# A change to a kernel

A Trainium2 kernel in raw Bass. Each change is traced through the code before it is run; then its result is given, and at the end why.

## The inputs

The reference program's inputs, by name, type and shape:

~~~text
x: float32 [32, 100, 512]
ctx_512: float32 [32, 361, 128]
L0_attn_wq: float32 [512, 16, 128]
L0_attn_wk: float32 [512, 16, 128]
L0_attn_wv: float32 [512, 16, 128]
L0_attn_wo: float32 [16, 128, 512]
L0_attn_q_scale: float32 [128]
L0_attn_k_scale: float32 [128]
L0_xattn_Wq: float32 [512, 512]
L0_xattn_Wkv_expand: float32 [1024, 128]
L0_xattn_Wout: float32 [512, 512]
L0_ffn_Wg: float32 [1408, 512]
L0_ffn_Wu: float32 [1408, 512]
L0_ffn_Wd: float32 [512, 1408]
L0_ffn_Wr: float32 [8, 512]
L0_ffn_Ag: float32 [8, 16, 512]
L0_ffn_Bg: float32 [8, 1408, 16]
L0_ffn_Au: float32 [8, 16, 512]
L0_ffn_Bu: float32 [8, 1408, 16]
L0_ffn_Ad: float32 [8, 16, 1408]
L0_ffn_Bd: float32 [8, 512, 16]
~~~

## The kernel

This version passes the check below. Parts that the changes do not touch are left out, as marked.

~~~python
from contextlib import ExitStack
import numpy as np
import concourse.bass as bass
from concourse import mybir
ALU = mybir.AluOpType
ACT = mybir.ActivationFunctionType
AX = mybir.AxisListType
F32 = mybir.dt.float32
F16 = mybir.dt.float16
BF16 = mybir.dt.bfloat16
P = 128
S = 100
E = 512
KC = E // P
H = 16
D = 128
HG = 4
NHG = H // HG
GB = 5
TILES = 25
# ... lines 21 to 23 left out
ROWS = 112
# ... lines 25 to 29 left out
FC = F // P
NE = 8
R = 16
L = 128
CD = E // H
# ... lines 35 to 37 left out
MEM = 53208
def tiles_of(nb):
    n = -(-nb * S // P)
    assert nb * S % n == 0
    return n, nb * S // n
# ... lines 43 to 58 left out
def decoder_layer(nc, x, wq, wk, wv, wo, q_scale, k_scale, ctxT_in, cwq, cwkv_in, cwo, wg, wu, wd,
                  ag, au, ad, bg, bu, bd, wr, x1, out):
    NB = x.shape[0] // S
    FULL, REST = NB // GB, NB % GB
    NT, TM = tiles_of(GB)
    GS = GB * S
    STEPS, ALL = NHG * NB, NHG * TILES
    assert NB * S == TILES * P and NB == 32
    with ExitStack() as ctx:
# ... lines 68 to 72 left out
        class Cut:
            def __init__(self, at):
                self.at = at
            def __call__(self, shape, dt=F32):
                n = int(np.prod(shape))
                words = n if dt == F32 else (n + 1) // 2
                ap = mem[:, self.at:self.at + words]
                self.at += words
                assert self.at <= MEM, self.at
                if dt != F32:
                    ap = ap.bitcast(dt)
                names = "abcd"[:len(shape)]
                sizes = {k: v for k, v in zip(names, shape)}
                return ap.rearrange(f"p ({' '.join(names)}) -> p {' '.join(names)}", **sizes)
        cut = Cut(0)
        ident = cut([P])
        ident16 = cut([P], BF16)
        mask = cut([HG, S], BF16)
# ... lines 91 to 105 left out
        cut = Cut(w0_at)
# ... lines 107 to 110 left out
        ag_hi, ag_lo = cut([KC, P], F16), cut([KC, P], F16)
        au_hi, au_lo = cut([KC, P], F16), cut([KC, P], F16)
# ... lines 113 to 123 left out
        cut = Cut(stages_at)
# ... lines 125 to 131 left out
        assert cut.at <= w1_at
        cut = Cut(w1_at)
# ... lines 134 to 139 left out
        shared_end = cut.at
        coT_hi, coT_lo = cut([KC, GS], F16), cut([KC, GS], F16)
        nrm = Cut(cut.at)([NT, E])
# ... lines 143 to 153 stand in the diff
        spread = Cut(cut.at)([NT, 4, NE, R])
        gb = cut([GS])
        ub = cut([GS])
# ... lines 157 to 160 left out
        tmp = cut([4, GS])
        cut = Cut(a_rest)
        xr = cut([3, E])
        probs = cut([HG, S])
        assert cut.at <= hb_at
        cut = Cut(hb_at)
        stage_b = Cut(cut.at)([2, 2048])
        cut = Cut(cut.at + -cut.at % 8)
        pT = cut([2, 2 * HG, ROWS], F16)
        p_split = cut([2, 2, HG, D], F16)
        assert cut.at <= hb_at + 2048
        cut = Cut(hb_at + 2048)
        xin = cut([3, E])
        cut = Cut(hb_at + 4096)
        cut = Cut(cut.at + -cut.at % 8)
# ... lines 176 to 191 left out
        mx = cut([HG])
        den = cut([HG])
        rden = cut([HG])
        ps = ctx.enter_context(nc.psum_tensor("ps", [P, 8, 512], F32))
        ps_v, ps_s, ps_w, ps_o = (ps[:, b, :] for b in range(4, 8))
        names = ("ident0 ident half scales qks wld0 wld1 whi wlo xin0 xin1 xin2 bst mv var rstd xn lnT xhi "
                 "xlo qp kp sqq sqk ss ms rr qf khi klo qhi qlo qkT0 qkT1 vp ve vb0 vb1 s mx sub exp den rden "
# ... lines 199 to 205 stand in the diff
        block = ctx.enter_context(nc.Block())
        FIRST_STEP = projected_step(0) - 4
        def turned_tile(n):
# ... lines 209 to 251 left out
        def fills_b(n):
            return sum(slot_b(k) == slot_b(n) for k in range(n + 1))
        def before_b(n):
            return max([k for k in range(n) if slot_b(k) == slot_b(n)], default=-1)
        def b_pieces_split(n):
            return [k for k, at in enumerate(B_SPLIT) if at == n]
        def b_pieces_loaded(n):
            return [k for k, at in enumerate(B_SPLIT) if at - 1 == n]
        def over_groups(eng, group):
            with eng.Fori(0, FULL - 1) as g:
                group(g, GB, GB)
            group(FULL - 1, GB, REST)
            if REST:
# ... lines 265 to 278 stand in the diff
            return [t for t in range(nt) if -(-(t + 1) * tm // S) <= nb - 1]
        w_src = [w.rearrange("(c p) n -> p c n", p=P) for w in (wq, wk, wv)]
        wo_src = wo.rearrange("(h d) n -> d h n", d=D)
# ... lines 282 to 285 left out
        def piece(k, hi):
# ... lines 287 to 291 left out
        B_PIECES = []
# ... lines 293 to 321 left out
        def beside_first(b):
            return range(len(B_PIECES))[B_IN_A + 2 * b:B_IN_A + 2 * b + 2]
        LINKS = 18
        @block.sync
        def _(sp):
# ... lines 327 to 337 left out
            def load_piece_b(n):
                src, chunks, width, _ = B_PIECES[n]
# ... lines 340 to 423 left out
            def layer(g, nb, nxt):
                nt, tm = tiles_of(nb)
                t0 = sp.snap(g * GS) if nxt == GB else g * GS
                b0 = sp.snap(g * GB) if nxt == GB else g * GB
                if nxt:
                    ahead, keys = rows_of(x1[GS:, :], t0, nxt), keys_of(b0, nxt, GB)
                    sp.wait_ge(c["v"], g * GB + nb)
                    load_keys(keys, nxt)
                    sp.wait_ge(c["moved"], g + 1)
                    sp.wait_ge(c["yn"], g * 2 * NT + 2 * nt)
                    load_rows(yn, ahead, nxt, "yn_in")
                    sp.wait_ge(c["lnT"], (g + 1) * 2 * NT + tiles_of(nxt)[0])
                    load_rows(yn, ahead, nxt, "y")
                sp.wait_ge(c["add"], g * NT + nt)
                b0 = sp.snap(g * GB) if nxt == GB else g * GB
                sp.dma_start(rows_of(out, b0 * S, nb), y[0:tm, 0:nt, :]).then_inc(c["out"], 16)
# ... lines 440 to 448 left out
        def _(pool):
# ... lines 450 to 452 left out
            pool.affine_select(out=ident[:, :], in_=ident[:, :], compare_op=ALU.not_equal, fill=1.0,
                               base=0, pattern=[[-1, P]], channel_multiplier=1).then_inc(s["ident"], 1)
# ... lines 455 to 459 left out
            pool.affine_select(out=ident16[:, :], in_=ident16[:, :], compare_op=ALU.not_equal,
                               fill=1.0, base=0, pattern=[[-1, P]],
                               channel_multiplier=1).then_inc(c["mask"], 1)
            pool.affine_select(out=mask[0:S, :, :], in_=mask[0:S, :, :], compare_op=ALU.is_ge,
                               fill=-1e30, base=0, pattern=[[0, HG], [-1, S]],
                               channel_multiplier=1).then_inc(c["mask"], 1)
# ... lines 466 to 473 left out
            def norm(n):
                pool.wait_ge(s["rden"], n + 1)
                pool.tensor_tensor(probs[0:S, :, :], probs[0:S, :, :],
                                   rden[0:S, :].unsqueeze(2).to_broadcast([S, HG, S]),
                                   ALU.mult).then_inc(s["norm"], 1)
            def probs_lo(n):
                pool.wait_ge(s["phi"], n + 1)
                pool.tensor_tensor(p_split[0:S, n % 2, 1, :, 0:S], probs[0:S, :, :],
                                   p_split[0:S, n % 2, 0, :, 0:S], ALU.subtract).then_inc(s["plo"], 1)
# ... lines 483 to 500 left out
            def layer(g, nb, nxt):
                gs = nb * S
                for j in range(FC):
                    for i in range(3):
                        if i == 0:
                            pool.wait_ge(c["sg0"], g * FC + j + 1)
                            pool.wait_ge(c["ub"], g * FC + j + 1)
                        else:
                            pool.wait_ge(c["sgs"], g * 2 * FC + 2 * j + i)
                            pool.wait_ge(c["us"], g * 2 * FC + 2 * j + i)
                        if j:
                            pool.wait_ge(c["hlo"], g * 3 * FC + 3 * (j - 1) + i + 1)
                        pool.tensor_tensor(hh[:, i, 0:gs], gate[:, i, 0:gs],
                                           ub[:, 0:gs] if i == 0 else up[:, i - 1, 0:gs],
                                           ALU.mult).then_inc(c["h"], 1)
                    if nxt and j == LN_STATS_CHUNK:
                        nt, tm = tiles_of(nxt)
                        power(0, nt, tm, (g + 1) * (NT + 1) + 1)
                if nxt:
# ... lines 520 to 531 stand in the diff
                    pool.wait_ge(c["out"], g * 16)
                pool.wait_ge(c["x2"], g * NT + nt)
                pool.tensor_tensor(y[0:tm, 0:nt, :], yn[0:tm, 0:nt, :],
# ... lines 535 to 541 stand in the diff
                act.wait_ge(s[f"wld{k % 2}"], 16 * (k // 2 + 1))
                if k >= 8:
                    act.wait_ge(s["w"], TILES * (k // 4 - 1))
                act.activation(piece(k, True), stages[:, k % 2, :, :], ACT.Copy,
                               scale=W_SCALE).then_inc(s["whi"], 1)
            def split_b_hi(n):
# ... lines 548 to 551 left out
                elif n == 6:
# ... lines 553 to 559 left out
                elif n == 15:
                    act.wait_ge(s["vp"], ALL)
                    act.wait_ge(s["kp"], ALL)
                else:
                    act.wait_ge(s["w"], ALL)
# ... lines 565 to 570 left out
            def rows_hi(u):
                act.wait_ge(s["lnT"], u + 1)
                act.activation(xT_hi[:, :, u * P:(u + 1) * P],
                               bank("rows", u).rearrange("p (c t) -> p c t", c=KC),
                               ACT.Copy).then_inc(s["xhi"], 1)
# ... lines 576 to 610 left out
            def take_o_hi(n):
# ... lines 612 to 619 left out
                op.then_inc(s["ohi"], 1)
# ... lines 621 to 639 left out
            def row_hi(count, t, tm, bank):
                act.wait_ge(c["lnT"], count + t + 1)
                act.activation(yT_hi[:, :, t * tm:(t + 1) * tm],
                               ps[:, bank, 0:KC * tm].rearrange("p (c t) -> p c t", c=KC),
                               ACT.Copy).then_inc(c["lnhi"], 1)
            def cross_attention(g, nb, last_nb):
# ... lines 646 to 649 left out
                for b in range(nb):
                    act.wait_ge(c["v"], g * GB + b + 1)
                    act.activation(cv[0:S, b, :], ps[0:S, 2 + b % 2, :], ACT.Copy,
                                   scale=CV_SCALE).then_inc(c["ve"], 1)
                if last_nb:
                    act.wait_ge(c["dsum"], g)
                    act.activation(d_hi[:, 0:last_nb * S], tmp[:, 0, 0:last_nb * S],
                                   ACT.Copy).then_inc(c["dhi"], 1)
                for m in range(KC):
                    act.wait_ge(c["qp"], g * KC + m + 1)
# ... lines 660 to 687 stand in the diff
                nt, tm = tiles_of(nb)
                gs = nb * S
                act.wait_ge(c["top"], g + 1)
                act.activation(rt["p"][0:tm, 0:nt, :], rt["p"][0:tm, 0:nt, :],
                               ACT.Exp).then_inc(c["rexp"], 1)
                for k in range(4):
                    act.wait_ge(c["mT"], g * 4 + k + 1)
                    act.activation(msk[:, k, 0:gs], ps[:, 2 + k % 2, 0:gs],
                                   ACT.Copy).then_inc(c["mTe"], 1)
                for i in range(4):
                    act.wait_ge(c["am"], g * 4 + i + 1)
                    act.activation(am_hi[:, i, 0:gs], tmp[:, i, 0:gs], ACT.Copy).then_inc(c["ahi"], 1)
                def half_h(i, jj):
# ... lines 701 to 703 left out
                    act.activation(hb_hi[:, jj, 0:gs] if i == 0 else hs_hi[:, i - 1, 0:gs],
                                   hh[:, i, 0:gs], ACT.Copy).then_inc(c["hhi"], 1)
                for j in range(FC):
                    act.wait_ge(c["base"], g * 2 * FC + 2 * j + 1)
                    if j:
                        act.wait_ge(c["gs"], g * 2 * FC + 2 * j)
                    act.activation(gb[:, 0:gs], ps[:, 0, 0:gs], ACT.Copy).then_inc(c["gb"], 1)
# ... lines 711 to 717 left out
                    act.wait_ge(c["base"], g * 2 * FC + 2 * j + 2)
# ... lines 719 to 731 left out
                else:
                    act.wait_ge(c["dsum"], g + 1)
                    act.activation(d_hi[:, 0:gs], tmp[:, 0, 0:gs], ACT.Copy).then_inc(c["dhi"], 1)
# ... lines 735 to 737 left out
        def _(dve):
# ... lines 739 to 743 left out
            def split_b_lo(n):
                _, _, _, parts = B_PIECES[n]
                dve.wait_ge(c["whi"], n + 1)
                for hi, lo, a, b in parts:
                    src = stage_b[:, slot_b(n), a:b]
                    if len(hi.shape) == 3:
                        src = src.rearrange("p (c n) -> p c n", c=hi.shape[1])
                    op = dve.scalar_tensor_tensor(out=lo, in0=src, scalar=W_SCALE, in1=hi,
                                                  op0=ALU.mult, op1=ALU.subtract)
                op.then_inc(c["wlo"], 1)
# ... lines 754 to 805 left out
            def subtract_max(n):
                sc = ps_s[0:S, 0:HG * S].rearrange("p (h t) -> p h t", h=HG)
                dve.wait_ge(s["s"], n + 1)
                dve.tensor_reduce(mx[0:S, :], sc, AX.X, ALU.max).then_inc(s["mx"], 1)
# ... lines 810 to 862 left out
            def row_lo(count, t, tm, bank):
                dve.wait_ge(c["lnhi"], count + t + 1)
                dve.tensor_tensor(yT_lo[:, :, t * tm:(t + 1) * tm],
                                  ps[:, bank, 0:KC * tm].rearrange("p (c t) -> p c t", c=KC),
                                  yT_hi[:, :, t * tm:(t + 1) * tm], ALU.subtract).then_inc(c["lnlo"], 1)
# ... lines 868 to 875 left out
            for n in range(FIRST_STEP, STEPS + 3):
# ... lines 877 to 887 left out
                if n == -4:
                    dve.wait_ge(s["scales"], 32)
                    dve.tensor_tensor(qks[:, :], qf[:, 0, :], qf[:, 1, :],
                                      ALU.mult).then_inc(s["qks"], 1)
# ... lines 892 to 906 left out
                for k in b_pieces_split(n):
                    split_b_lo(k)
                for u in projected_at(n):
                    sum_squares(u, 0)
                if n == B_STATS:
                    first_stats(0, GB)
                if n == B_NORM:
                    first_rows(0, GB)
            def add_out(g, t, tm):
# ... lines 916 to 922 stand in the diff
                dve.wait_ge(c["ad"], g * FC + FC)
                for i in range(2):
                    dve.scalar_tensor_tensor(out=tmp[:, i, 0:gs], in0=ps[:, 6 + i, 0:gs],
                                             scalar=LORA / W_SCALE, in1=msk[:, 2 + i, 0:gs],
                                             op0=ALU.mult, op1=ALU.mult).then_inc(c["dt"], 1)
                dve.wait_ge(c["dt"], g * 2 + 2)
                dve.tensor_tensor(tmp[:, 0, 0:gs], tmp[:, 0, 0:gs], tmp[:, 1, 0:gs],
                                  ALU.add).then_inc(c["dsum"], 1)
                dve.wait_ge(c["dhi"], g + 1)
                dve.tensor_tensor(d_lo[:, 0:gs], tmp[:, 0, 0:gs], d_hi[:, 0:gs],
                                  ALU.subtract).then_inc(c["dlo"], 1)
            def cross_attention(g, nb, last_nb):
                nt, tm = tiles_of(nb)
                gs = nb * S
                for t in range(min(nt, 2)):
                    row_lo(g * 2 * NT, t, tm, t)
                for m in range(KC):
                    dve.wait_ge(c["ck"], g * KC + m + 1)
                    dve.tensor_copy(ckT[:, m, 0:gs], ps[:, 2 + m, 0:gs]).then_inc(c["cke"], 1)
                for t in range(2, nt):
# ... lines 943 to 972 stand in the diff
                                             scalar=1 / (CV_SCALE * W_SCALE), in1=yn[0:tm, t, :],
                                             op0=ALU.mult, op1=ALU.add).then_inc(c["x2"], 1)
                    dve.wait_ge(c["x2"], g * NT + t + 1)
# ... lines 976 to 1016 stand in the diff
                dve.wait_ge(c["rl"], g + 1)
                chain = [g * LINKS]
                def link(ins):
# ... lines 1020 to 1022 left out
                def wide(name):
                    return col[name][0:tm, 0:nt].unsqueeze(2).to_broadcast([tm, nt, NE])
                dve.wait_ge(c["rank"], NE)
                lg, p, a, z = (rt[n][0:tm, 0:nt, :] for n in "lpab")
                link(dve.tensor_scalar(lg, ps[0:tm, 6, 0:nt * NE].rearrange("p (t e) -> p t e", e=NE),
                                       1 / (X_SCALE * W_SCALE), None, ALU.mult))
                link(dve.tensor_reduce(col["m"][0:tm, 0:nt], lg, AX.X, ALU.max))
                dve.tensor_tensor(p, lg, wide("m"), ALU.subtract).then_inc(c["top"], 1)
# ... lines 1031 to 1034 left out
                for k, w in enumerate(("w1", "w2")):
# ... lines 1036 to 1039 left out
                    link(dve.tensor_tensor(sel[k][0:tm, 0:nt, :], a, wide("m"), ALU.is_equal))
                    link(dve.tensor_tensor(sel[2 + k][0:tm, 0:nt, :], sel[k][0:tm, 0:nt, :], wide(w),
                                           ALU.mult))
                    if k == 0:
                        link(dve.scalar_tensor_tensor(out=p, in0=sel[0][0:tm, 0:nt, :], scalar=-2.0,
                                                      in1=p, op0=ALU.mult, op1=ALU.add))
                for k in range(4):
                    dve.tensor_copy(spread[0:tm, 0:nt, k, :, :],
                                    sel[k][0:tm, 0:nt, :].unsqueeze(3).to_broadcast([tm, nt, NE, R])
                                    ).then_inc(c["spread"], 1)
                for i in range(4):
                    if i == 0:
                        dve.wait_ge(c["mTe"], g * 4 + 4)
                        dve.wait_ge(c["a"], g * 2 + 2)
                    dve.scalar_tensor_tensor(out=tmp[:, i, 0:gs], in0=ps[:, 4 + i // 2, 0:gs],
                                             scalar=X_SCALE * LORA / (X_SCALE * W_SCALE),
                                             in1=msk[:, i % 2, 0:gs], op0=ALU.mult,
                                             op1=ALU.mult).then_inc(c["am"], 1)
                for i in range(4):
                    dve.wait_ge(c["ahi"], g * 4 + i + 1)
                    dve.tensor_tensor(am_lo[:, i, 0:gs], tmp[:, i, 0:gs], am_hi[:, i, 0:gs],
                                      ALU.subtract).then_inc(c["alo"], 1)
                def lo_h(i, j):
# ... lines 1063 to 1065 left out
                    dve.tensor_tensor(lo, hh[:, i, 0:gs], hi, ALU.subtract).then_inc(c["hlo"], 1)
                for j in range(FC):
# ... lines 1068 to 1070 left out
                    for i in (1, 2):
# ... lines 1072 to 1075 left out
                        dve.tensor_tensor(gate[:, i, 0:gs], ps[:, 2 * i, 0:gs], gb[:, 0:gs],
                                          ALU.add).then_inc(c["gs"], 1)
                        dve.wait_ge(c["ub"], g * FC + j + 1)
                        dve.scalar_tensor_tensor(out=up[:, i - 1, 0:gs], in0=ps[:, 2 * i + 1, 0:gs],
                                                 scalar=H_SCALE / (X_SCALE * W_SCALE),
                                                 in1=ub[:, 0:gs], op0=ALU.mult,
                                                 op1=ALU.add).then_inc(c["us"], 1)
# ... lines 1083 to 1099 left out
        def _(pe):
            pe.wait_ge(s["ident"], 1)
            def three(out_ap, pairs):
                mm = None
                for i, (ah, al, bh, bl) in enumerate(pairs):
                    pe.matmul(out_ap, ah, bh, start=(i == 0), stop=False)
                    pe.matmul(out_ap, ah, bl, start=False, stop=False)
                    mm = pe.matmul(out_ap, al, bh, start=False, stop=(i == len(pairs) - 1))
# ... lines 1108 to 1112 left out
            def turn_rows(u):
                pe.wait_ge(s["xn"], u + 1)
                bank_free("rows", u)
                for e in range(KC):
                    mm = pe.transpose(bank("rows", u)[:, e * P:(e + 1) * P], xin[:, u % 3, e * P:(e + 1) * P],
# ... lines 1118 to 1130 left out
            def scores(n):
                hg, b = divmod(n, NB)
                u, first = hg * TILES + (b * S + S - 1) // P, hg * TILES + b * S // P
                at = first % SLOTS * P + b * S % P
                for k in (u - 1, u):
                    if k >= 0:
                        pe.wait_ge(s[f"qkT{k % 2}"], turned(k))
                if n:
                    pe.wait_ge(s["sub"], n)
                for h in range(HG):
                    q_hi, q_lo, k_hi, k_lo = (qkT[:, i * HG + h, at:at + S] for i in range(4))
                    mm = three(ps_s[0:S, h * S:(h + 1) * S], [(q_hi, q_lo, k_hi, k_lo)])
                mm.then_inc(s["s"], 1)
# ... lines 1144 to 1154 left out
            def mix_values(n):
# ... lines 1156 to 1161 left out
                if n:
                    pe.wait_ge(s["olo"], n)
                for h in range(HG):
                    a, b = h * D, (h + 1) * D
                    mm = three(ps_o[:, h * S:(h + 1) * S],
                               [(v[0:S, n % 3, 0, a:b], v[0:S, n % 3, 1, a:b],
                                 pT[0:S, n % 2, h, 0:S], pT[0:S, n % 2, HG + h, 0:S])])
                mm.then_inc(s["o"], 1)
            def project_wo(w):
# ... lines 1171 to 1173 left out
                pe.wait_ge(s["olo"], hg * NB + (t * P + P - 1) // S + 1)
                if w:
                    pe.wait_ge(s["add"], w)
# ... lines 1177 to 1192 left out
            pe.wait_ge(s["add"], ALL)
            pe.wait_ge(c["wlo"], B_FIRST)
            pe.wait_ge(c["wkv"], 16)
            pe.wait_ge(c["mask"], 5)
            def turn_row(count, src, t, tm, bank):
                pe.wait_ge(c["yn"], count + t + 1)
                for e in range(KC):
                    mm = pe.transpose(ps[:, bank, e * tm:(e + 1) * tm],
                                      src[0:tm, t, e * P:(e + 1) * P], ident[0:tm, 0:tm])
                mm.then_inc(c["lnT"], 1)
            def chunks(w):
                return [w[:, e, :] for e in range(KC)]
            def wide(out_ap, w_hi, w_lo, a, b, gs):
                return three(out_ap, [(w_hi[e][:, a:b], w_lo[e][:, a:b],
                                       yT_hi[:, e, 0:gs], yT_lo[:, e, 0:gs]) for e in range(KC)])
            def project_out(g, piece, tm):
# ... lines 1209 to 1223 stand in the diff
                pe.wait_ge(c["hlo"], g * 3 * FC + 3 * j + 3)
                for i in range(2):
                    pe.matmul(ps[:, 6 + i, 0:gs], ad_hi[:, j, :], hs_hi[:, i, 0:gs],
# ... lines 1227 to 1229 left out
                    mm = pe.matmul(ps[:, 6 + i, 0:gs], ad_lo[:, j, :], hs_hi[:, i, 0:gs],
                                   start=False, stop=(j == FC - 1))
                mm.then_inc(c["ad"], 1)
            def cross_attention(g, nb, last_nb):
                nt, tm = tiles_of(nb)
                gs = nb * S
                made = [0]
                def some_out(n):
                    for _ in range(n if last_nb else 0):
                        project_out(g - 1, made[0], tiles_of(last_nb)[1])
                        made[0] += 1
# ... lines 1241 to 1250 left out
                for m in range(KC):
                    pe.matmul(ps[:, 2 + m, 0:gs], cwkv[:, m * P:(m + 1) * P], ctxT[:, 0:gs],
                              start=True, stop=True).then_inc(c["ck"], 1)
                if last_nb:
                    down_factors(g - 1, last_nb * S, FC - 1)
                for t in range(2, nt):
                    pe.wait_ge(c["lnlo"], g * 2 * NT + t - 1)
                    turn_row(g * 2 * NT, yn, t, tm, t % 2)
                for b in range(nb):
                    if b < 2:
                        pe.wait_ge(c["cke"], g * KC + b + 1)
                    else:
                        pe.wait_ge(c["ve"], g * GB + b - 1)
                    pe.matmul(ps[0:S, 2 + b % 2, :], ctxT[:, b * S:(b + 1) * S], cwkv[:, E:2 * E],
                              start=True, stop=True).then_inc(c["v"], 1)
                pe.wait_ge(c["lnlo"], g * 2 * NT + nt)
                for m in range(KC):
                    if m == 2:
# ... lines 1269 to 1337 stand in the diff
                        (yT_hi[:, e, t * tm:(t + 1) * tm], yT_lo[:, e, t * tm:(t + 1) * tm],
                         wr_hi[:, e, :], wr_lo[:, e, :]) for e in range(KC)])
                mm.then_inc(c["rl"], 1)
                wide(ps[:, 4, 0:gs], chunks(ag_hi), chunks(ag_lo), 0, P, gs).then_inc(c["a"], 1)
                wide(ps[:, 5, 0:gs], chunks(au_hi), chunks(au_lo), 0, P, gs).then_inc(c["a"], 1)
                if last_nb:
                    pe.wait_ge(c["add"], (g - 1) * NT + tiles_of(last_nb)[0])
            def layer(g, nb, nxt):
                nt, tm = tiles_of(nb)
                gs = nb * S
                for k in range(4):
                    pe.wait_ge(c["spread"], g * 4 + k + 1)
                    if k >= 2:
                        pe.wait_ge(c["mTe"], g * 4 + k - 1)
                    for t in range(nt):
                        mm = pe.transpose(ps[:, 2 + k % 2, t * tm:(t + 1) * tm],
                                          spread[0:tm, t, k, :, :].rearrange("p e r -> p (e r)"),
                                          ident[0:tm, 0:tm])
                    mm.then_inc(c["mT"], 1)
                for j in range(FC):
# ... lines 1358 to 1361 left out
                    wide(ps[:, 0, 0:gs], wg_hi, wg_lo, f0, f1, gs).then_inc(c["base"], 1)
                    if j:
                        pe.wait_ge(c["ub"], g * FC + j)
                    wide(ps[:, 1, 0:gs], wu_hi, wu_lo, f0, f1, gs).then_inc(c["base"], 1)
# ... lines 1366 to 1426 left out
~~~

## The check

Each version is built for the chip and then run in the instruction-level simulator with its race detector on. The run must end, and the outputs must be finite and agree with the reference within bounds. A version can fail by a data race, a semaphore race, a deadlock, NaN or inf, wrong values, a read of memory that it has not written, or a refusal by the build. The simulator fills memory that was never written with NaN and refuses most reads of bytes that still belong to an earlier tile.

## Change 1, to the kernel above

~~~diff
--- before.py
+++ after.py
@@ -143,11 +143,14 @@
         qpT = cut([KC, GS])
         ckT = cut([KC, GS])
         cv = cut([GB, E])
-        cprobs = cut([4, HG, S])
         cpT = cut([4, HG, S])
-        cmx = cut([4, HG])
-        cden = cut([4, HG])
-        crden = cut([4, HG])
+        co, cden_r = cut([KC, S]), cut([KC, S])
+        mxT = cut([S])
+        masked = cut([HG, S])
+        cut = Cut(MEM - 560)
+        minus = cut([HG, S])
+        ones = cut([CD])
+        mxs = cut([4, CD])
         cut = Cut(shared_end)
         am_hi, am_lo = cut([4, GS], F16), cut([4, GS], F16)
         msk = cut([4, GS])
@@ -199,7 +202,7 @@
                  "norm phi plo pz pT0 pT1 vlo o ohi olo w xr0 xr1 xr2 add st0 st1 st2")
         s = {n: sem("s_" + n) for n in names.split()}
         names = ("wld0 wld1 whi wlo wkv mask rank y yn_in ctx out bst mv var rstd yn lnT lnhi lnlo "
-                 "qp qpe ck cke v ve sc mx sub exp den rden norm pT pTe pv ohi olo w x2 "
+                 "qp qpe ck cke v ve const sc masked mx mxT mxe st exp causal pv rden co ohi olo w x2 "
                  "rl top rexp chain spread mT mTe a am ahi alo base gb sg0 ub lora gs us sgs "
                  "h hhi hlo ad dt dsum dhi dlo yp add moved")
         c = {n: sem("c_" + n) for n in names.split()}
@@ -265,14 +268,19 @@
                 group(FULL, REST, 0)
         LN_STATS_CHUNK, LN_ROWS_CHUNK = FC - 5, FC - 4
         OUT_PIECES = NT * (FC + 1)
-        OUT_AT, OUT_AFTER = {}, (6, 6)
+        OUT_FIRST, OUT_AT, OUT_AFTER = 4, {}, {}
+        OUT_AT[GB] = [[4, 1, 3]] + [[3, 1, 3]] * (GB - 2) + [[3, 1, 0]]
+        OUT_AT[REST] = [[8, 2, 5]] + [[6, 1, 5]] * (REST - 2) + [[8, 2, 0]]
         for nb in (GB, REST):
-            n = (OUT_PIECES - sum(OUT_AFTER)) // (nb + 1) // 6
-            OUT_AT[nb] = [[0, 0, 0, 0, 6 * n]] + [[n, n, n, n, 2 * n]] * (nb - 1) + [[n, n, n, 0, 3 * n]]
-            assert sum(map(sum, OUT_AT[nb])) + sum(OUT_AFTER) == OUT_PIECES
+            rest = OUT_PIECES - OUT_FIRST - sum(map(sum, OUT_AT[nb]))
+            OUT_AFTER[nb] = (rest - rest // 2, rest // 2)
         def out_tiles_at(b, nb, last_nb):
-            done = [sum(map(sum, OUT_AT[nb][:n])) // (FC + 1) for n in (max(b - 1, 0), b)]
-            return range(*done) if last_nb else range(0)
+            made = [OUT_FIRST + sum(map(sum, OUT_AT[nb][:n])) + sum(OUT_AT[nb][n][:2])
+                    for n in range(nb)] + [OUT_PIECES - OUT_AFTER[nb][1], OUT_PIECES]
+            done = [0] + [n // (FC + 1) for n in made]
+            return range(done[b], done[b + 1]) if last_nb else range(0)
+        def out_bank(t):
+            return (7, 4)[t % 2]
         QP_BANKS = (0, 1, 4, 5)
         def early_tiles(nb):
             nt, tm = tiles_of(nb)
@@ -520,12 +528,24 @@
                     cross_attention(g + 1, nxt, nb)
             def cross_attention(g, nb, last_nb):
                 nt, tm = tiles_of(nb)
+                if not last_nb:
+                    pool.wait_ge(s["add"], ALL)
+                pool.memset(ones[0:S, :], 1.0).then_inc(c["const"], 1)
+                pool.memset(mxs[0:S, :, :], 0.0).then_inc(c["const"], 1)
+                pool.memset(minus[:, :, :], 0.0).then_inc(c["const"], 1)
+                for i in range(4):
+                    pool.wait_ge(c["const"], g * 7 + 3 + i)
+                    pool.affine_select(out=minus[:, :, :], in_=minus[:, :, :],
+                                       compare_op=ALU.not_equal, fill=-1.0, base=-i * CD,
+                                       pattern=[[-1, HG], [0, S]],
+                                       channel_multiplier=1).then_inc(c["const"], 1)
                 for b in range(nb):
                     for i in range(4):
-                        pool.wait_ge(c["rden"], g * 4 * GB + 4 * b + i + 1)
-                        pool.tensor_tensor(cprobs[0:S, i, :, :], cprobs[0:S, i, :, :],
-                                           crden[0:S, i, :].unsqueeze(2).to_broadcast([S, HG, S]),
-                                           ALU.mult).then_inc(c["norm"], 1)
+                        pool.wait_ge(c["exp"], g * 4 * GB + 4 * b + i + 1)
+                        pool.affine_select(out=cpT[0:S, i, :, :], in_=cpT[0:S, i, :, :],
+                                           compare_op=ALU.is_ge, fill=0.0, base=0,
+                                           pattern=[[0, HG], [1, S]],
+                                           channel_multiplier=-1).then_inc(c["causal"], 1)
                 for t in range(nt):
                     power(t, t + 1, tm, g * (NT + 1) + t + 2)
                 if last_nb:
@@ -535,7 +555,10 @@
                                    one[0:tm, :].unsqueeze(2).to_broadcast([tm, nt, E]),
                                    ALU.mult).then_inc(c["moved"], 1)
             cross_attention(0, GB, 0)
-            over_groups(pool, layer)
+            for g in range(FULL):
+                layer(g, GB, GB if g < FULL - 1 else REST)
+            if REST:
+                layer(FULL, REST, 0)
         @block.scalar
         def _(act):
             def split_hi(k):
@@ -660,28 +683,22 @@
                     act.activation(qpT[:, m, 0:gs], ps[:, QP_BANKS[m], 0:gs], ACT.Copy,
                                    scale=float(CD) ** -0.5 / (X_SCALE * W_SCALE)
                                    ).then_inc(c["qpe"], 1)
-                for b in range(nb + 1):
-                    for i in range(4):
-                        if b:
-                            r = 4 * (b - 1) + i
-                            act.wait_ge(c["pT"], g * 4 * GB + r + 1)
-                            if b >= 2:
-                                act.wait_ge(c["pv"], g * 4 * GB + 4 * (b - 1))
-                            act.activation(cpT[0:S, i, :, :],
-                                           ps[0:S, 4 + i % 2, 0:HG * S].rearrange(
-                                               "p (h t) -> p h t", h=HG),
-                                           ACT.Copy).then_inc(c["pTe"], 1)
-                        if b < nb:
-                            act.wait_ge(c["sub"], g * 4 * GB + 4 * b + i + 1)
-                            act.activation(cprobs[0:S, i, :, :], cprobs[0:S, i, :, :],
-                                           ACT.Exp).then_inc(c["exp"], 1)
+                def take_o(b):
+                    act.wait_ge(c["co"], g * GB + b + 1)
+                    act.activation(coT_hi[:, :, b * S:(b + 1) * S], co[:, :, :],
+                                   ACT.Copy).then_inc(c["ohi"], 1)
+                for b in range(nb):
                     for n in (beside_first(b) if not last_nb else []):
                         split_b_hi(n)
                     if b:
-                        act.wait_ge(c["pv"], g * 4 * GB + 4 * b)
-                        act.activation(coT_hi[:, :, (b - 1) * S:b * S],
-                                       ps[:, 6, 0:KC * S].rearrange("p (c t) -> p c t", c=KC),
-                                       ACT.Copy).then_inc(c["ohi"], 1)
+                        act.wait_ge(c["pv"], g * GB + b)
+                        take_o(b - 1)
+                    for i in range(4):
+                        act.wait_ge(c["st"], g * 4 * GB + 4 * b + i + 1)
+                        act.activation(cpT[0:S, i, :, :],
+                                       ps[0:S, i, 0:HG * S].rearrange("p (h t) -> p h t", h=HG),
+                                       ACT.Exp).then_inc(c["exp"], 1)
+                take_o(nb - 1)
                 for t in range(nt):
                     row_hi(g * 2 * NT + nt, t, tm, t)
             def layer(g, nb, nxt):
@@ -916,7 +933,7 @@
                 if t == 0:
                     dve.wait_ge(c["moved"], g + 1)
                 dve.wait_ge(c["yp"], g * NT + t + 1)
-                dve.scalar_tensor_tensor(out=y[0:tm, t, :], in0=ps[0:tm, 7, :],
+                dve.scalar_tensor_tensor(out=y[0:tm, t, :], in0=ps[0:tm, out_bank(t), :],
                                          scalar=1 / (H_SCALE * W_SCALE), in1=y[0:tm, t, :],
                                          op0=ALU.mult, op1=ALU.add).then_inc(c["add"], 1)
             def sum_down(g, gs):
@@ -943,30 +960,40 @@
                     row_lo(g * 2 * NT, t, tm, t % 2)
                 if last_nb:
                     sum_down(g - 1, last_nb * S)
-                def take_o(b):
-                    dve.wait_ge(c["ohi"], g * GB + b + 1)
-                    dve.tensor_tensor(coT_lo[:, :, b * S:(b + 1) * S],
-                                      ps[:, 6, 0:KC * S].rearrange("p (c t) -> p c t", c=KC),
-                                      coT_hi[:, :, b * S:(b + 1) * S],
-                                      ALU.subtract).then_inc(c["olo"], 1)
-                def shift_scores(b, i):
+                def largest_scores(b, i):
                     n = g * 4 * GB + 4 * b + i
                     sc = ps[0:S, i, 0:HG * S].rearrange("p (h t) -> p h t", h=HG)
                     dve.wait_ge(c["sc"], n + 1)
-                    dve.tensor_reduce(cmx[0:S, i, :], sc, AX.X, ALU.max).then_inc(c["mx"], 1)
+                    if b or i:
+                        dve.wait_ge(c["mx"], n)
+                    dve.tensor_tensor(masked[0:S, :, :], sc, mask[0:S, :, :],
+                                      ALU.add).then_inc(c["masked"], 1)
+                    if b and i == 0:
+                        dve.wait_ge(c["mxT"], g * GB + b)
+                    dve.wait_ge(c["masked"], n + 1)
+                    dve.tensor_reduce(mxs[0:S, i, 0:HG], masked[0:S, :, :], AX.X,
+                                      ALU.max).then_inc(c["mx"], 1)
+                def take_largest(b):
+                    dve.wait_ge(c["mxT"], g * GB + b + 1)
                     if b:
-                        dve.wait_ge(c["pT"], n - 3)
-                    dve.wait_ge(c["mx"], n + 1)
-                    dve.tensor_tensor(cprobs[0:S, i, :, :], sc,
-                                      cmx[0:S, i, :].unsqueeze(2).to_broadcast([S, HG, S]),
-                                      ALU.subtract).then_inc(c["sub"], 1)
-                def sum_probs(b, i):
-                    n = g * 4 * GB + 4 * b + i
-                    dve.wait_ge(c["exp"], n + 1)
-                    dve.tensor_reduce(cden[0:S, i, :], cprobs[0:S, i, :, :], AX.X,
-                                      ALU.add).then_inc(c["den"], 1)
-                    dve.wait_ge(c["den"], n + 1)
-                    dve.reciprocal(crden[0:S, i, :], cden[0:S, i, :]).then_inc(c["rden"], 1)
+                        dve.wait_ge(c["st"], g * 4 * GB + 4 * b)
+                    dve.tensor_copy(mxT[:, :], ps[:, 5, KC * S:(KC + 1) * S]).then_inc(c["mxe"], 1)
+                def divide(b):
+                    dve.wait_ge(c["pv"], g * GB + b + 1)
+                    if b:
+                        dve.wait_ge(c["olo"], g * GB + b)
+                    dve.reciprocal(cden_r[:, :, :],
+                                   ps[:, 5, 0:KC * S].rearrange("p (c t) -> p c t", c=KC)
+                                   ).then_inc(c["rden"], 1)
+                    dve.wait_ge(c["rden"], g * GB + b + 1)
+                    dve.tensor_tensor(co[:, :, :],
+                                      ps[:, 6, 0:KC * S].rearrange("p (c t) -> p c t", c=KC),
+                                      cden_r[:, :, :], ALU.mult).then_inc(c["co"], 1)
+                def take_o(b):
+                    dve.wait_ge(c["ohi"], g * GB + b + 1)
+                    dve.tensor_tensor(coT_lo[:, :, b * S:(b + 1) * S], co[:, :, :],
+                                      coT_hi[:, :, b * S:(b + 1) * S],
+                                      ALU.subtract).then_inc(c["olo"], 1)
                 def add_residual(t):
                     dve.wait_ge(c["w"], g * NT + t + 1)
                     dve.scalar_tensor_tensor(out=yn[0:tm, t, :], in0=ps[0:tm, t, :],
@@ -976,41 +1003,44 @@
                     row_stats(g * 2 * NT + nt + t, t, t + 1, tm)
                 def norm(t):
                     norm_row(nrm, t, tm, g * (NT + 1) + t + 2)
-                early = early_tiles(nb)
-                for b in range(nb + 1):
+                def some_out(b):
                     for t in out_tiles_at(b, nb, last_nb):
                         add_out(g - 1, t, tiles_of(last_nb)[1])
-                    if b < nb:
-                        for i in range(4):
-                            shift_scores(b, i)
-                            if i:
-                                sum_probs(b, i - 1)
-                        sum_probs(b, 3)
-                        for n in (beside_first(b) if not last_nb else []):
-                            split_b_lo(n)
-                    else:
-                        dve.wait_ge(c["y"], g * 16 + 16)
-                        for k, t in enumerate(early):
-                            add_residual(t)
-                            if k == 1:
-                                norm(early[0])
+                early = early_tiles(nb)
+                dve.wait_ge(c["const"], g * 7 + 7)
+                for b in range(nb):
+                    for i in range(4):
+                        largest_scores(b, i)
+                    take_largest(b)
+                    if b:
+                        divide(b - 1)
+                    some_out(b)
                     if b:
                         take_o(b - 1)
-                for t in out_tiles_at(nb + 1, nb, last_nb):
-                    add_out(g - 1, t, tiles_of(last_nb)[1])
-                for t in early[len(early) > 1:]:
+                    for n in (beside_first(b) if not last_nb else []):
+                        split_b_lo(n)
+                dve.wait_ge(c["y"], g * 16 + 16)
+                for t in early[:2]:
+                    add_residual(t)
+                norm(early[0])
+                divide(nb - 1)
+                take_o(nb - 1)
+                for t in early[1:2]:
+                    norm(t)
+                for t in early[2:]:
+                    add_residual(t)
+                for t in early[:2]:
+                    row_lo(g * 2 * NT + nt, t, tm, t)
+                for t in early[2:]:
                     norm(t)
                 for t in range(len(early), nt):
                     add_residual(t)
-                for t in early:
-                    if t < 2:
-                        row_lo(g * 2 * NT + nt, t, tm, t)
+                some_out(nb)
                 for t in range(len(early), nt):
                     norm(t)
                 for t in range(min(2, len(early)), nt):
                     row_lo(g * 2 * NT + nt, t, tm, t)
-                if last_nb:
-                    add_out(g - 1, tiles_of(last_nb)[0] - 1, tiles_of(last_nb)[1])
+                some_out(nb + 1)
             def layer(g, nb, nxt):
                 nt, tm = tiles_of(nb)
                 gs = nb * S
@@ -1209,15 +1239,17 @@
                 t, j = divmod(piece, FC + 1)
                 a, b = t * tm, (t + 1) * tm
                 if piece == 0:
+                    pe.wait_ge(c["dsum"], g + 1)
+                if piece == FC:
                     pe.wait_ge(c["dlo"], g + 1)
-                elif j == 0:
-                    pe.wait_ge(c["add"], g * NT + t)
+                if j == 0 and t >= 2:
+                    pe.wait_ge(c["add"], g * NT + t - 1)
                 h_hi, h_lo, w_hi, w_lo = ((hb_hi[:, j, a:b], hb_lo[:, j, a:b], wd_hi[:, j, :],
                                            wd_lo[:, j, :]) if j < FC else
                                           (d_hi[:, a:b], d_lo[:, a:b], bd_hi[:, :], bd_lo[:, :]))
-                pe.matmul(ps[0:tm, 7, :], h_hi, w_hi, start=(j == 0), stop=False)
-                pe.matmul(ps[0:tm, 7, :], h_hi, w_lo, start=False, stop=False)
-                mm = pe.matmul(ps[0:tm, 7, :], h_lo, w_hi, start=False, stop=(j == FC))
+                pe.matmul(ps[0:tm, out_bank(t), :], h_hi, w_hi, start=(j == 0), stop=False)
+                pe.matmul(ps[0:tm, out_bank(t), :], h_hi, w_lo, start=False, stop=False)
+                mm = pe.matmul(ps[0:tm, out_bank(t), :], h_lo, w_hi, start=False, stop=(j == FC))
                 if j == FC:
                     mm.then_inc(c["yp"], 1)
             def down_factors(g, gs, j):
@@ -1269,69 +1301,90 @@
                         pe.wait_ge(c["cke"], g * KC + KC)
                     wide(ps[:, QP_BANKS[m], 0:gs], chunks(cwq_hi), chunks(cwq_lo), m * P, (m + 1) * P, gs
                          ).then_inc(c["qp"], 1)
+                some_out(OUT_FIRST)
                 pe.wait_ge(c["ve"], g * GB + nb)
                 pe.wait_ge(c["cke"], g * KC + KC)
                 pe.wait_ge(c["qpe"], g * KC + KC)
+                def scores(b):
+                    for i in range(4):
+                        if b:
+                            pe.wait_ge(c["exp"], g * 4 * GB + 4 * (b - 1) + i + 1)
+                    for m in range(KC):
+                        for i in range(4):
+                            r0 = i * CD
+                            mm = pe.matmul(ps[0:S, i, m * S:(m + 1) * S],
+                                           qpT[r0:r0 + CD, m, b * S:(b + 1) * S],
+                                           ckT[r0:r0 + CD, m, b * S:(b + 1) * S],
+                                           start=True, stop=True)
+                            if m == KC - 1:
+                                mm.then_inc(c["sc"], 1)
+                def largest(b):
+                    pe.wait_ge(c["mx"], g * 4 * GB + 4 * b + 4)
+                    pe.transpose(ps[:, 5, KC * S:(KC + 1) * S],
+                                 mxs[0:S, :, :].rearrange("p i k -> p (i k)"),
+                                 ident[0:S, 0:S]).then_inc(c["mxT"], 1)
+                def shifted_scores(b):
+                    pe.wait_ge(c["mxe"], g * GB + b + 1)
+                    for m in range(KC):
+                        for i in range(4):
+                            r0 = i * CD
+                            pe.matmul(ps[0:S, i, m * S:(m + 1) * S],
+                                      ckT[r0:r0 + CD, m, b * S:(b + 1) * S],
+                                      qpT[r0:r0 + CD, m, b * S:(b + 1) * S],
+                                      start=True, stop=False)
+                        for i in range(4):
+                            r0 = i * CD
+                            mm = pe.matmul(ps[0:S, i, m * S:(m + 1) * S],
+                                           minus[r0:r0 + CD, m, :], mxT[r0:r0 + CD, :],
+                                           start=False, stop=True)
+                            if m == KC - 1:
+                                mm.then_inc(c["st"], 1)
                 def mix(b):
-                    pe.wait_ge(c["pTe"], g * 4 * GB + 4 * b)
-                    if b >= 2:
-                        pe.wait_ge(c["olo"], g * GB + b - 1)
+                    pe.wait_ge(c["causal"], g * 4 * GB + 4 * b + 4)
+                    if b:
+                        pe.wait_ge(c["co"], g * GB + b)
                     for m in range(KC):
                         for i in range(4):
                             h = 4 * m + i
-                            mm = pe.matmul(ps[i * CD:(i + 1) * CD, 6, m * S:(m + 1) * S],
-                                           cv[0:S, b - 1, h * CD:(h + 1) * CD], cpT[0:S, i, m, :],
+                            pe.matmul(ps[i * CD:(i + 1) * CD, 6, m * S:(m + 1) * S],
+                                      cv[0:S, b, h * CD:(h + 1) * CD], cpT[0:S, i, m, :],
+                                      start=True, stop=True)
+                    for m in range(KC):
+                        for i in range(4):
+                            mm = pe.matmul(ps[i * CD:(i + 1) * CD, 5, m * S:(m + 1) * S],
+                                           ones[0:S, :], cpT[0:S, i, m, :],
                                            start=True, stop=True)
-                            if m == KC - 1:
-                                mm.then_inc(c["pv"], 1)
+                    mm.then_inc(c["pv"], 1)
                 def project(t):
+                    pe.wait_ge(c["exp"], g * 4 * GB + 4 * (nb - 1) + t + 1)
                     pe.wait_ge(c["olo"], g * GB + -(-(t + 1) * tm // S))
                     three(ps[0:tm, t, :], [
                         (coT_hi[:, e, t * tm:(t + 1) * tm], coT_lo[:, e, t * tm:(t + 1) * tm],
                          cwo_hi[:, e, :], cwo_lo[:, e, :]) for e in range(KC)]).then_inc(c["w"], 1)
                 early = early_tiles(nb)
-                for b in range(nb + 1):
-                    if b < nb:
-                        for i in range(4):
-                            if b:
-                                pe.wait_ge(c["sub"], g * 4 * GB + 4 * (b - 1) + i + 1)
-                            pe.matmul(ps[0:S, i, 0:HG * S], ident16[0:S, 0:S],
-                                      mask[0:S, :, :].rearrange("p h k -> p (h k)"),
-                                      start=True, stop=False)
-                        for m in range(KC):
-                            for i in range(4):
-                                r0 = i * CD
-                                mm = pe.matmul(ps[0:S, i, m * S:(m + 1) * S],
-                                               qpT[r0:r0 + CD, m, b * S:(b + 1) * S],
-                                               ckT[r0:r0 + CD, m, b * S:(b + 1) * S],
-                                               start=False, stop=(m == KC - 1))
-                                if m == KC - 1:
-                                    mm.then_inc(c["sc"], 1)
-                    for i in range(4):
-                        if b:
-                            pe.wait_ge(c["norm"], g * 4 * GB + 4 * (b - 1) + i + 1)
-                            if i >= 2:
-                                pe.wait_ge(c["pTe"], g * 4 * GB + 4 * (b - 1) + i - 1)
-                            for m in range(KC):
-                                mm = pe.transpose(ps[0:S, 4 + i % 2, m * S:(m + 1) * S],
-                                                  cprobs[0:S, i, m, :], ident[0:S, 0:S])
-                            mm.then_inc(c["pT"], 1)
-                            if b == nb and 1 <= i <= len(early):
-                                if i == 1:
-                                    pe.wait_ge(c["sub"], g * 4 * GB + 4 * nb)
-                                project(early[i - 1])
-                        some_out(OUT_AT[nb][b][i])
+                for b in range(nb):
+                    scores(b)
                     if b:
-                        mix(b)
-                    some_out(OUT_AT[nb][b][4])
+                        mix(b - 1)
+                    some_out(OUT_AT[nb][b][0])
+                    largest(b)
+                    some_out(OUT_AT[nb][b][1])
+                    shifted_scores(b)
+                    some_out(OUT_AT[nb][b][2])
                 for t in early[:2]:
-                    turn_row(g * 2 * NT + nt, nrm, t, tm, t)
+                    project(t)
+                mix(nb - 1)
+                for t in early[2:]:
+                    project(t)
+                turn_row(g * 2 * NT + nt, nrm, 0, tm, 0)
                 for t in range(len(early), nt):
                     project(t)
-                some_out(OUT_AFTER[0])
+                for t in early[1:2]:
+                    turn_row(g * 2 * NT + nt, nrm, t, tm, t)
+                some_out(OUT_AFTER[nb][0])
                 for t in range(min(2, len(early)), nt):
                     turn_row(g * 2 * NT + nt, nrm, t, tm, t)
-                some_out(OUT_AFTER[1])
+                some_out(OUT_AFTER[nb][1])
                 pe.wait_ge(c["lnlo"], g * 2 * NT + 2 * nt)
                 for t in range(nt):
                     mm = three(ps[0:tm, 6, t * NE:(t + 1) * NE], [
~~~

### Trace

1. Hunks in order.
 - Buffers: `cprobs`, `cmx`, `cden`, `crden` go. `co`, `cden_r`, `mxT`, `masked` come, and `minus`, `ones`, `mxs` sit at `MEM - 560`.
 - Semaphores: `sub den norm pT pTe` go from `c`; `const masked mxT mxe st causal co` come.
 - Schedule: `OUT_FIRST`, new `OUT_AT`/`OUT_AFTER`, `out_tiles_at`, and `out_bank(t) = (7, 4)[t % 2]`.
 - Pool: memsets, selects on `minus`, causal select on `cpT`, unrolled groups.
 - ACT: exp from banks 0-3 into `cpT`, `take_o` from `co`.
 - DVE: `add_out` reads `out_bank(t)`; max, division and tail order are rewritten.
 - PE: `project_out` uses `out_bank(t)` with relaxed waits; scores, transposed shifted scores, mix, denominators and tail order are rewritten.

2. Space at the top. CD = 512/16 = 32. `minus` 4·100 = 400 words, `ones` 32, `mxs` 4·32 = 128: 560, ending exactly at MEM, so the assertion holds. What else occupies those words depends on left-out lines. The first group's `pool.wait_ge(s["add"], ALL)` covers the first phase; aliasing with later buffers cannot be settled from print.

3. Is the shift arithmetic right? The select's expression is p - 32i - h, so `minus` is -1 at partition 32i + h. `mxs[0:S, i, 0:HG]` transposed puts the maximum of (i, m) on row 32i + m of `mxT`. `minus[r0:r0+CD, m, :]` against `mxT[r0:r0+CD, :]` therefore subtracts that query's maximum for every key. The other columns of `mxs` are zeroed by Pool, and `const` ≥ 7(g+1) is waited for by DVE before `mxs` is written. All written before read.

4. PSUM flags there. In bank i, block m gets start=True, then start=False on the same columns. The next m's start clears the bank's bits only after block m is finished, so no partial sum is lost. Row tile i always writes bank i, which keeps clear of the Trainium skill's PSUM warning on different row tiles in one bank.

5. Bank 5 holds denominators (columns 0-399) and the transposed maxima (400-499). Trip b=1: PE runs `mix(0)`, then `largest(1)` transposes. DVE copies out in `take_largest(1)`, then `divide(0)` reads bank 5. PE next writes bank 5 in `mix(1)`, which waits `co` ≥ g·5 + 1, incremented by `divide(0)` after its reciprocal. `shifted_scores(1)` has already waited `mxe`. Bank 6 is covered by the same `co`.

6. `cpT` and banks 0-3. `scores(b)` waits `exp` for each i of b-1, so ACT has read the bank. Pool's causal select follows `exp`; `mix` waits `causal`; ACT's next write of `cpT` follows `pv`. `co` is overwritten by `divide(b)` after `olo` ≥ g·5 + b, which implies ACT's `ohi` read as well. Closed.

7. Do the output pieces deadlock? FC's definition is left out, but the old assertion needs 4(FC+1) - 12 to be a multiple of 36, so FC = 11 is the smallest fit, with 48 pieces. For GB: 4 + 8 + 21 + 4 = 37, rest 11, `OUT_AFTER` (6, 5). `made` = 9, 16, 23, 30, 37, 43, 48, so `done` = 0, 0, 1, 1, 2, 3, 3, 4. DVE adds tile 0 at b=1, tile 1 at b=3, tile 2 at b=4, tile 3 at `some_out(nb + 1)`. Piece 24 falls in b=2's last chunk and waits for tile 0's add, already possible at b=1. Piece 36 falls in b=4's middle chunk and waits for tile 1's add, done at b=3. No cycle.

8. REST = 2: 4 + 15 + 10 = 29, rest 19, (10, 9). `made` = 14, 29, 39, 48 gives tiles 0, 1, 2, 3 at b = 0, 1, 2, 3. Piece 24 waits for tile 0, whose piece 11 lies before `largest(0)`; piece 36 waits for tile 1, whose piece 23 lies before `largest(1)`. No cycle. The tail: `early_tiles(GB)` is [0, 1, 2]; PE projects 0, 1, mixes, projects 2, turns row 0, projects 3, turns row 1. DVE's order of residuals, divide, norm and `row_lo` never needs a later PE step. Closed.

9. Relaxed waits in `project_out`. Bank 7 at piece 0 waits `dsum`, after DVE's reads of banks 6 and 7. Piece 11 waits `dlo`. Bank 4 for tile 1 starts at piece 12, after `qpe` ≥ KC has freed query bank 4. Tiles 2 and 3 wait `add` for t-2, the previous tile in their bank. The start of each tile is guarded.

10. Who writes bank 4 after the last tile? Tile 3 is in `(7, 4)[3 % 2]` = bank 4; for `last_nb` = GB there are always four tiles. PE's order at the end: `some_out(OUT_AFTER[nb][1])`, finishing piece 47 and incrementing `yp`; then `pe.wait_ge(c["lnlo"], g * 2 * NT + 2 * nt)`; router matmuls into bank 6; then `wide(ps[:, 4, 0:gs], chunks(ag_hi), ...)`, which writes bank 4. Only after both `wide` calls comes `pe.wait_ge(c["add"], (g - 1) * NT + tiles_of(last_nb)[0])`.

11. Does `lnlo` order tile 3's read before that write? DVE's tail runs `row_lo(g * 2 * NT + nt, t, tm, t)` for the last rows, which supplies the final `lnlo`, and only then `some_out(nb + 1)`, that is `add_out(g - 1, 3, 125)` reading `ps[0:tm, out_bank(t), :]` = bank 4. Numbers for g=1: PE passes at `lnlo` = 8 + 8 = 16, while `add` may still be 3; the wait for 4 stands after the writes. No other increment by DVE after that add is waited for by PE in between: `three` and `wide` as printed contain only matmuls.

12. Could PE's in-order work cover it? The router's matmuls (48 with N = 8) only pass time; they are no ordering against DVE. Before this change the last tile lived in bank 7, which nothing wrote before the late `add` wait, so that wait's place was adequate then. Now the PE write and the DVE read touch the same words and the same bank × quadrants, and the Trainium skill's PSUM page says such a pair on two engines is not arbitrated and is a collision. The partition ranges 0-124 and 0-127 overlap, columns 0-499 too.

13. Remaining places. Operands: Pool touches only SBUF; reciprocal and multiply each have one PSUM input; `ones`, `minus`, `mxT` are fp32 matmul operands against fp32. Exp before the causal fill can grow for masked keys, but the fill of 0.0 replaces those values before PE reads them; no overflow is shown by the code.

14. Weighing: the arithmetic, waits and schedule close, except bank 4. The unordered pair recurs at every group with `last_nb`, from g=1 on, regardless of schedule, and a detector that follows semaphores should report it before any value check. The unseen aliasing of the top 560 words is a lesser risk of the same kind. Forecast: a data race between `wide(ps[:, 4, ...])` on PE and DVE's `add_out` of the last tile.

Verdict before the run: it fails with a data race (chance of passing: 5 in 100).

### Result

The version failed with a data race.

~~~text
PsumBankConflict: PSUM bank conflict (core 0): PE WRITE(ps) and the earlier DVE READ(ps) both use PSUM bank 4, partitions 0-31, and nothing orders them: the earlier instruction is DVE instruction #2691 and engine PE is only synchronized with DVE instructions through #2690.
Prior Instruction I-14010 : DVE TensorScalarPtr wait:S[c_yp]>=R[DVE_tmp_13299] out=[dt.float32@mem_set+35169:[[53208, 125], [1, 512]]] in=[dt.float32@ps_set+2048:[[4096, 125], [1, 512]], 0.001953125, dt.float32@mem_set+35169:[[53208, 125], [1, 512]]] op0=AluOpType.mult reverse0=False op1=AluOpType.add reverse1=False apply_transpose=False is_tensor_scalar_addr=False is_scalar_tensor_tensor=True is_tensor_tensor_scan=False negate_second_output=False  update:S[c_add]++1
Current Instruction I-26778 :  PE Matmult out=[dt.float32@ps_set+2048:[[4096, 128], [1, 500]]] in=[dt.float16@mem_set+63266:[[106416, 128], [1, 500]], dt.float16@mem_set+11106:[[106416, 128], [1, 128]]] start_tensor_calc=True stop_tensor_calc=False tile_size=(128, 128) tile_position=(0, 0) 
~~~

## Trying a fix

Steps 10 and 11 found this: the Prior Instruction, DVE #2691, is `add_out` of tile 3 reading bank 4 over 125 partitions, and the Current Instruction is the first `chunks(ag_hi)` matmul. PE knows DVE only through #2690. PE's `add` wait must precede that bank 4 write.

~~~diff
--- before.py
+++ after.py
@@ -1392,8 +1392,8 @@
                          wr_hi[:, e, :], wr_lo[:, e, :]) for e in range(KC)])
                 mm.then_inc(c["rl"], 1)
+                if last_nb:
+                    pe.wait_ge(c["add"], (g - 1) * NT + tiles_of(last_nb)[0])
                 wide(ps[:, 4, 0:gs], chunks(ag_hi), chunks(ag_lo), 0, P, gs).then_inc(c["a"], 1)
                 wide(ps[:, 5, 0:gs], chunks(au_hi), chunks(au_lo), 0, P, gs).then_inc(c["a"], 1)
-                if last_nb:
-                    pe.wait_ge(c["add"], (g - 1) * NT + tiles_of(last_nb)[0])
             def layer(g, nb, nxt):
                 nt, tm = tiles_of(nb)
~~~

The moved wait counts all four `add` increments of group g-1, so tile 3's read of bank 4 ends before the write. DVE's last `add_out` needs only `yp`, which PE has issued already, and no `a` increment, so no cycle arises. No count or space total changes. The remaining risk is a second fault that the race hid, in the last group or in the unprinted uses of the top 560 words. Chance of passing: 82 in 100.

The patched version passed the check.

The pass confirms that the earlier `add` wait orders tile 3's read before PE's bank 4 write, and that the build and simulator accept the new place; the patched version was not run on a chip. It is a cure. It gives up one overlap: the `au` matmuls into bank 5, which do not touch the add's bank, now also follow that wait. The printed lines show no other place to mend.

## Why change 1 failed

The Trainium skill's PSUM page gives the rule: two engines on one bank and quadrant need an order, and by that page an overlap raises an error and corrupts reads. Before the change every tile was summed in bank 7, which PE did not write between the last tile's matmuls and the late wait. The missing order is real on a chip; whether the router matmuls' delay would hide it was not run.

The trace in hindsight. Steps 10 and 11 decided it, and they hold.

Two details of step 7 are false. It says that FC's definition is left out, but `FC = F // P` is printed; it is F that is left out. It also says "FC = 11 is the smallest fit". FC = 2 gives 4·3 - 12 = 0, also a multiple of 36; 11 is the next fit. The piece counts of steps 7 and 8 rest on that inference, and recount correctly from it.

Step 2's doubt about the top 560 words rested on left-out lines; the patched version keeps those buffers and passes in the simulator.

To carry over. When a change moves an output to other PSUM banks, find the next writer of each bank after the last tile there, and check that some wait orders that tile's read before that write; the wait that was enough for the old bank may stand too late.
